# A change to a kernel

A Trainium2 kernel in raw Bass. Each change is traced through the code before it is run; then its result is given, and at the end why.

## The inputs

From the reference program:

~~~python
kernel_name = 'mk_gnn_resnorm_d2_gnn_r8_8beab9'
~~~

The reference program's inputs, by name, type and shape:

~~~text
x: float32 [6250, 128]
src: int32 [100000]
dst: int32 [100000]
edge_attr_16: float32 [100000, 16]
L0_gnn_W1: float32 [272, 128]
L0_gnn_b1: float32 [128]
L0_gnn_W2: float32 [128, 128]
L0_gnn_b2: float32 [128]
L0_gnn_W3: float32 [256, 128]
L0_gnn_b3: float32 [128]
L0_gnn_W4: float32 [128, 128]
L0_gnn_b4: float32 [128]
L1_gnn_eps: float32 []
L1_gnn_W1: float32 [128, 128]
L1_gnn_b1: float32 [128]
L1_gnn_W2: float32 [128, 128]
L1_gnn_b2: float32 [128]
L1_gnn_gamma: float32 [128]
L1_gnn_beta: float32 [128]
~~~

## The kernel

This version passes the check below. Parts that the changes do not touch are left out, as marked.

~~~python
from contextlib import ExitStack
import concourse.bass as bass
from concourse import mybir
ACT = mybir.ActivationFunctionType
ALU = mybir.AluOpType
AX_X = mybir.AxisListType.X
F32 = mybir.dt.float32
I32 = mybir.dt.int32
ds = bass.ds
P = 128
D = 128
FE = 16
CH = 4
GE = CH * P
W = 64
PW = 2 * W
# ... lines 17 to 20 left out
LN_EPS = 1e-5
def done(n):
    return n + 1 + START
def landed(n):
    return 16 * (n + 1) + START
def build(nc, x, src, dst, ef, W1, b1, W2, b2, W3, b3, W4, b4, eps, V1, c1, V2, c2, gamma, beta, out):
    N, E = x.shape[0], src.shape[0]
# ... lines 28 to 30 left out
    NT = -(-N // P)
    NPAD = NT * P
# ... lines 33 to 35 left out
    LAST_ROWS = N - (NT - 1) * P
# ... lines 37 to 41 left out
    A_d = nc.dram_tensor("src_term", (NPAD, D), F32).ap()
    B_d = nc.dram_tensor("dst_term", (NPAD, D), F32).ap()
    x1_d = nc.dram_tensor("layer1_input", (NPAD, D), F32).ap()
    with ExitStack() as ctx:
        def sb(name, shape, dt=F32):
            return ctx.enter_context(nc.sbuf_tensor(name, shape, dt))
# ... lines 48 to 52 left out
            return counters[engine][-1]
        ident = sb("ident", [P, P])
        ones = sb("ones", [P, P])
# ... lines 56 to 63 stand in the diff
        own_rows = sb("own_rows", [P, P // FE])
        w2 = sb("w2", [P, D])
        w2t = sb("w2t", [P, D])
        w3 = sb("w3", [P, 2, D])
        w23 = sb("w23", [P, D])
        cdeg = sb("cdeg", [P, D])
        w4 = sb("w4", [P, D])
        v1 = sb("v1", [P, D])
        v2 = sb("v2", [P, D])
        b1_bc = sb("b1_bc", [P, D])
        b4_bc = sb("b4_bc", [P, D])
        c2_bc = sb("c2_bc", [P, D])
        gamma_bc = sb("gamma_bc", [P, D])
        beta_bc = sb("beta_bc", [P, D])
        b2_col = sb("b2_col", [P, 1])
        b3_col = sb("b3_col", [P, 1])
        c1_col = sb("c1_col", [P, 1])
        one_eps = sb("one_eps", [P, 1])
# ... lines 82 to 99 left out
        xT = sb("xT", [P, NPAD])
        S = sb("S", [P, NPAD])
        T = sb("T", [P, NPAD])
# ... lines 103 to 112 left out
        ef_s = sb("ef_s", [P, 2, 2 * CH * FE])
        oh = sb("oh", [P, 2, 2 * CH, PW])
        pre = sb("pre", [P, 2, CH * D])
# ... lines 116 to 131 stand in the diff
        dst_in = sem("dst_in")
        wef_in = sem("wef_in")
        w_in = sem("w_in")
        x_in = [sem(f"x_in{u}") for u in range(2)]
        A_out = [sem(f"A_out{u}") for u in range(2)]
        gathered0 = [sem(f"gathered0_{s}") for s in range(4)]
# ... lines 138 to 141 left out
        consts = sem("consts")
# ... lines 143 to 172 left out
        staged0 = counter("staged0", "dve")
        ohT_made = counter("ohT_made", "dve")
        oh_made = counter("oh_made", "dve")
# ... lines 176 to 179 left out
        pre_made = counter("pre_made", "dve")
        msg_made = counter("msg_made", "act")
        sums_ps = counter("sums_ps", "pe")
# ... lines 183 to 185 left out
        oh1_made = counter("oh1_made", "dve")
        agg_ps = counter("agg_ps", "pe")
# ... lines 188 to 214 left out
        xt_in = counter("xt_in", "sp")
        upd_ps = counter("upd_ps", "pe")
        hid_made = counter("hid_made", "act")
        hnew_ps = counter("hnew_ps", "pe")
        xb_made = counter("xb_made", "dve")
        v_made = counter("v_made", "dve")
# ... lines 221 to 224 left out
        var_eps_made = counter("var_eps_made", "pool")
        pool_rstd_made = counter("pool_rstd_made", "pool")
        x1_made = counter("x1_made", "dve")
        x1_out = counter("x1_out", "act")
        x1_turned = counter("x1_turned", "pe")
        T_init = counter("T_init", "act")
        x1_in = counter("x1_in", "sp")
        z_ps = counter("z_ps", "pe")
        z_made = counter("z_made", "act")
        r_ps = counter("r_ps", "pe")
        rb_made = counter("rb_made", "dve")
        r_made = counter("r_made", "dve")
# ... lines 237 to 240 left out
        rg_made = counter("rg_made", "dve")
        rh_made = counter("rh_made", "dve")
# ... lines 243 to 247 left out
        o_made = counter("o_made", "dve")
        o_out = counter("o_out", "act")
# ... lines 250 to 268 stand in the diff
                            body(s - lag, slot, (s - lag) // 2)
            first = 2 + reach + reach % 2
            for s in range(first):
                step(s, s % 2, None)
            with eng.Fori(first // 2, loop_to // 2) as half:
# ... lines 274 to 277 left out
        def blocks(eng, *stages):
            def sized(body):
                return lambda b, u, t: body(b, u, t, TAIL if isinstance(b, int) and b == NB else BT)
            skewed(eng, NB + 1, [(lag, sized(body)) for lag, body in stages], NB)
        def at_blocks(**parts):
            return lambda b, u, t, nt: parts[f"b{b}"]() if isinstance(b, int) and f"b{b}" in parts else None
        def pairs(eng, *stages):
            skewed(eng, NPAIR, stages, NPAIR - 2)
        def is_last(k):
# ... lines 287 to 292 stand in the diff
            return isinstance(j, int) and j >= FIRST_ON_POOL
        def either_order(eng, ordered, any_order):
            eng.wait_ge(order_known, 1)
            n = [eng.value_load(misfit_count[0:1, i:i + 1], min_val=0, max_val=P * NPAIR + E) for i in range(2)]
            with eng.If(n[0] + n[1] > 0):
                any_order()
            with eng.Else():
                ordered()
        def all_groups(eng, group, tile=None):
            with eng.Fori(0, NG) as i:
                group(i)
                if tile:
# ... lines 305 to 323 stand in the diff
            return a.rearrange("(a n) -> a n", a=1)
        def col(a):
# ... lines 326 to 328 left out
        def _(sp):
            start_counters(sp, "sp")
            def load_rows(rows, of, s):
                sp.dma_start(rows[:, 0, :], of[0:P * GE].rearrange("(g e) -> g e", e=GE)).then_inc(s, 16)
                sp.dma_start(rows[0:GT - 1, 1, :],
                             of[P * GE:(NG - 1) * GE].rearrange("(g e) -> g e", e=GE)).then_inc(s, 16)
                sp.dma_start(rows[GT - 1:GT, 1, 0:LAST_E], row(of[(NG - 1) * GE:E])).then_inc(s, 16)
                sp.dma_start(rows[GT - 1:GT, 1, LAST_E:GE], row(of[E - (GE - LAST_E):E])).then_inc(s, 16)
            def load_block(b, u, t, nt):
                sp.wait_ge(x_turned, done(b - 2))
                if nt == BT:
                    sp.dma_start(xs[:, u, :, :], x[0:NB * BN, :].rearrange("(n t p) d -> p n t d", t=BT, p=P)
                                 [:, ds(b, 1), :, :].rearrange("p a t d -> p (a t) d")).then_inc(x_in[u], 16)
                else:
                    sp.dma_start(xs[0:LAST_ROWS, u, 0, :], x[NB * BN:N, :]).then_inc(x_in[u], 16)
# ... lines 344 to 355 left out
            def load_pair(k, u, t):
                last = is_last(k)
                sp.wait_ge(ohT_made, done(2 * k - 3))
                for h in range(2):
                    to = dst_bc[(1 - h) * W:(2 - h) * W, u, :]
                    if last and h:
                        sp.dma_start(to[:, 0:LAST_E], row(dst[(NG - 1) * GE:E]).to_broadcast([W, LAST_E])) \
                            .then_inc(dst_bc_in[u], 16)
                        sp.dma_start(to[:, LAST_E:GE], no_dst[:, :]).then_inc(dst_bc_in[u], 16)
                    else:
                        sp.dma_start(to, row(dst[ds((2 * k + h) * GE, GE)]).to_broadcast([W, GE])) \
                            .then_inc(dst_bc_in[u], 16)
                sp.wait_ge(ef_turned, done(k - 2))
                to = ef_s[:, u, :].rearrange("p (h f) -> p h f", h=2)
                if last:
                    e0 = 2 * k * GE
                    sp.dma_start(to[:, 0, :], ef[e0:e0 + GE, :].rearrange("(p j) f -> p (j f)", j=CH)) \
                        .then_inc(ef_in[u], 16)
                    sp.dma_start(to[0:LAST_P, 1, :],
                                 ef[e0 + GE:E, :].rearrange("(p j) f -> p (j f)", j=CH)).then_inc(ef_in[u], 16)
                    sp.dma_start(to[LAST_P:P, 1, :],
                                 ef[0:GE - LAST_E, :].rearrange("(p j) f -> p (j f)", j=CH)) \
                        .then_inc(ef_in[u], 16)
# ... lines 379 to 399 stand in the diff
                    .then_inc(ef_in[0], 16)
# ... lines 401 to 410 stand in the diff
            start_counters(pool, "pool")
            g = nc.gpsimd
            g.memset(ident[:, :], 0.0).then_inc(id_zero, 1)
# ... lines 414 to 419 stand in the diff
                   channel_multiplier=0, allow_small_or_imprecise_dtypes=True)
            g.memset(lo[:, :], 0.0)
# ... lines 422 to 424 left out
            g.affine_select(out=ident[:, :], in_=ident[:, :], compare_op=ALU.not_equal, fill=1.0, base=0,
                            pattern=[[-1, P]], channel_multiplier=1).then_inc(consts, 1)
            g.memset(cdeg[:, :], 0.0)
# ... lines 428 to 430 left out
            for u in range(2):
                for h in range(2):
                    shape = [P, CH, D]
                    g.tensor_tensor(terms_r[:, u, h, :, :], wef[:, :].unsqueeze(1).to_broadcast(shape),
                                    own_rows[:, h * CH:(h + 1) * CH].unsqueeze(2).to_broadcast(shape),
                                    ALU.mult).then_inc(wef_ready, 1)
            g.memset(S[:, :], 0.0)
            g.memset(T[:, :], 0.0).then_inc(zeroed, 1)
            for u in range(2):
                pool.wait_ge(A_out[u], 16 * SLOT_BLOCKS[u])
            def gather_rows(table, slot, indices, gathered):
                for j in range(CH):
                    g.indirect_dma_start(
                        out=gath[:, slot, j * D:(j + 1) * D], out_offset=None, in_=table[0:N, :],
                        in_offset=bass.IndirectOffsetOnAxis(ap=indices[:, j:j + 1], axis=0)).then_inc(gathered, 16)
            def gather_pair(table, staged, gathered, used):
                def body(k, u, t):
                    pool.wait_ge(staged, done(k))
                    pool.nop(nofuse=True)
                    for h in range(2):
                        pool.wait_ge(used, done(2 * k + (h - 4)) if used is pre_made else done(k - 2))
                        pool.nop(nofuse=True)
                        gather_rows(table, 2 * u + h, idx[:, u, h * CH:(h + 1) * CH], gathered[2 * u + h])
                return body
            def rsqrt0(j):
# ... lines 456 to 466 stand in the diff
                pool.wait_ge(any_staged, done(i))
                pool.nop(nofuse=True)
                gather_rows(A_d, 0, idx[:, 0, 0:CH], any_src_in)
                gather_rows(B_d, 1, idx[:, 1, 0:CH], any_dst_in)
            def any_rows(i):
                pool.wait_ge(any1_staged, done(i))
                pool.nop(nofuse=True)
                gather_rows(x1_d, 0, idx[:, 0, 0:CH], any1_x1_in)
            def any_order():
                pool.wait_ge(any_b_out, landed(NT - 1))
                all_groups(pool, any_terms)
                pool.wait_ge(x1_out, landed(NT - 1))
# ... lines 479 to 481 left out
        def _(act):
# ... lines 483 to 486 left out
            act.dma_start(wef[:, :], W1[2 * D:2 * D + FE, :].unsqueeze(0).to_broadcast([P // FE, FE, D])).then_inc(wef_in, 16)
            act.dma_start(b1_bc[:, :], row(b1).to_broadcast([P, D])).then_inc(wab_in, 16)
# ... lines 489 to 497 left out
            for to, of in ((w2[:, :], W2), (w3[:, :, :], W3.rearrange("(h k) n -> k h n", h=2)),
# ... lines 499 to 505 left out
                act.dma_start(to, of).then_inc(w_in, 16)
            def window_x(k, u, t):
                act.wait_ge(ef_turned, done(k - 1))
                for h in range(2):
                    at = act.value_load(bases[0:1, ds(k, 1), 1 + h], min_val=0, max_val=NPAD - W)
                    last = a.copy(xw[:, (1 - h) * W:(2 - h) * W], xT[:, ds(at, W)])
                last.then_inc(xw_made, 1)
            def edge_features(k, u, t):
                act.wait_ge(ef_turned, done(k))
                act.wait_ge(pre_ps, done(2 * k - 3))
                for h in range(2):
                    r = slice(h * W, (h + 1) * W)
                    a.copy(terms_l[r, u, h, :, :], bank[4][r, 0:P].unsqueeze(1).to_broadcast([W, CH, P]))
                    last = a.copy(terms_r[r, u, 1 - h, :, :], bank[4][r, P:2 * P].unsqueeze(1).to_broadcast([W, CH, P]))
                last.then_inc(efT_made, 1)
            def messages(k, u, t):
                for h in range(2):
                    g = 2 * k + h
                    act.wait_ge(pre_made, done(g))
                    act.wait_ge(sums_ps, done(k - 2))
                    a.activation(msg[:, 2 * u + h, :], pre[:, h, :], ACT.Silu).then_inc(msg_made, 1)
            def hidden0(j):
# ... lines 528 to 564 stand in the diff
                act.wait_ge(any_b_ps, done(j))
                a.copy(any_b[:, :], bank[4][:, P:2 * P]).then_inc(any_b_made, 1)
                act.wait_ge(any_b_made, done(j))
                act.dma_start(B_d[tile_cols(j), :], any_b[:, :]).then_inc(any_b_out, 16)
            def any_messages(i):
                act.wait_ge(any_ef_turned, done(i))
                act.wait_ge(any_pre_ps, done(i - 1))
                a.copy(terms_l[0:W, 0, 0, 0, :], bank[4][0:W, 0:P]).then_inc(any_efT_made, 1)
                act.wait_ge(any_pre_made, done(i))
# ... lines 574 to 583 stand in the diff
            start_counters(pe, "pe")
            mm = nc.tensor.matmul
            def turn_rows(rows_f, prep, banks_read, turned):
# ... lines 587 to 589 left out
                for q, n in ((0, P), (1, GT)):
                    for j in range(CH):
                        last = nc.tensor.transpose(
                            bank[6 + q][:, j * P:j * P + n],
                            rows_f[0:n, q, :].rearrange("g (p j) -> g j p", j=CH)[:, j, :], ident[0:n, 0:n])
                last.then_inc(turned, 1)
            pe.wait_ge(consts, 1)
            pe.wait_ge(wab_in, 16 * 2)
            def turn_x(b, u, t, nt):
                pe.wait_ge(x_in[u], 16 * (t + 1))
                pe.wait_ge(xTs_made, done(b - 2))
                for j in range(nt):
                    last = nc.tensor.transpose(bank[u][:, j * P:(j + 1) * P], xs[:, u, j, :], ident[:, :])
                last.then_inc(x_turned, 1)
            def terms(b, u, t, nt):
                pe.wait_ge(xTs_made, done(b))
                pe.wait_ge(A_made, done(b - 2))
                for j in range(nt):
                    last = mm(bank[2 + u][:, j * D:(j + 1) * D], xTs[:, u, j * P:(j + 1) * P], wab[:, 0:D],
# ... lines 609 to 633 left out
            def turn_ef(k, u, t):
# ... lines 635 to 638 left out
                mm(bank[4][:, P:2 * P], xw[:, :], wab[:, D:2 * D], start=True, stop=True).then_inc(ef_turned, 1)
            def pre_sums(k, u, t):
                pe.wait_ge(efT_made, done(k))
                pe.wait_ge(ohT_made, done(2 * k + 1))
                for h in range(2):
                    pe.wait_ge(pre_made, done(2 * k + h - 2))
                    for j in range(CH):
                        last = mm(bank[h][:, j * D:(j + 1) * D], terms_l[:, u, h, j, :], terms_r[:, u, h, j, :],
                                  start=True, stop=True)
                    last.then_inc(pre_ps, 1)
            def message_sums(k, u, t):
                pe.wait_ge(sums_added, done(k - 2))
                for c in range(2 * CH):
                    if c % CH == 0:
                        pe.wait_ge(msg_made, done(2 * k + c // CH))
                    mm(bank[2 + u][:, 0:PW], msg[:, 2 * u + c // CH, c % CH * D:(c % CH + 1) * D], oh[:, u, c, :],
                       start=c == 0, stop=c == 2 * CH - 1)
                mm(bank[2 + u][0:1, PW:2 * PW], deg_col[:, u:u + 1], ident[:, :],
# ... lines 657 to 677 stand in the diff
                for c in range(2 * CH):
                    s = 2 * u + c // CH
                    if c % CH == 0:
                        pe.wait_ge(gathered1[s], 16 * CH * (t + 1))
                    last = mm(bank[2 + u][:, 0:PW], gath[:, s, c % CH * D:(c % CH + 1) * D], oh[:, u, c, :],
                              start=c == 0, stop=c == 2 * CH - 1)
# ... lines 684 to 702 stand in the diff
                mm(bank[4][:, P:2 * P], xw[:, :], wab[:, D:2 * D], start=True, stop=True).then_inc(any_b_ps, 1)
            def any_pre(i):
                pe.wait_ge(any_ef_in, landed(i))
                pe.wait_ge(any_efT_made, done(i - 1))
                nc.tensor.transpose(bank[4][:, 0:P], ef_s[:, 0, :], ident[:, :]).then_inc(any_ef_turned, 1)
                pe.wait_ge(any_efT_made, done(i))
                pe.wait_ge(any_pre_made, done(i - 1))
                mm(bank[0][:, :], terms_l[0:W, 0, 0, 0, :], terms_r[0:W, 0, 0, :, :].rearrange("k j d -> k (j d)"),
# ... lines 711 to 716 left out
            def any_sums(rows, oh_ready, added, summed, n):
                pe.wait_ge(oh_ready, done(n))
                pe.wait_ge(added, done(n - 1))
                for j in range(CH):
                    mm(bank[2][:, 0:P], rows[:, 0, j * D:(j + 1) * D], oh[:, 0, j, :],
                       start=j == 0, stop=j == CH - 1)
                for j in range(CH):
                    last = mm(bank[2][0:1, P:2 * P], ones[:, 0:1], oh[:, 0, j, :], start=j == 0, stop=j == CH - 1)
# ... lines 725 to 739 stand in the diff
            start_counters(dve, "dve")
            ve_ = nc.vector
# ... lines 742 to 748 left out
            def to_float(rows, rows_f, landed, made):
                dve.wait_ge(landed, 16 * 4)
                ve_.tensor_copy(rows_f[:, 0, :], rows[:, 0, :])
                ve_.tensor_copy(rows_f[0:GT, 1, :], rows[0:GT, 1, :]).then_inc(made, 1)
            def keep_A(b, u, t, nt):
# ... lines 754 to 756 left out
                ve_.tensor_tensor(As[:, u, 0:nt, :], bank[2 + u][:, 0:nt * D].rearrange("p (t d) -> p t d", d=D),
                                  b1_bc[:, :].unsqueeze(1).to_broadcast([P, nt, D]), ALU.add).then_inc(A_made, 1)
# ... lines 759 to 762 left out
            def least_dst():
# ... lines 764 to 769 left out
                for q in range(2):
                    last = ve_.tensor_scalar(base_diag[:, q, :], ident[:, :], lo[:, q:q + 1], float(NPAD),
                                             ALU.mult, ALU.min)
                last.then_inc(diag_made, 1)
            def window_bases():
# ... lines 775 to 788 left out
                for h in range(2):
                    last = ve_.tensor_copy(bases[:, :, 1 + h], by_pair[0:1, :, h])
# ... lines 791 to 838 left out
            def one_hots(read, made):
                def body(k, u, t):
                    dve.wait_ge(read, done(k - 2))
                    shape = [P, 2 * CH, PW]
                    ve_.tensor_tensor(oh[:, u, :, :], iota_w[:, :].unsqueeze(1).to_broadcast(shape),
                                      dst_rel[:, ds(k * (2 * CH), 2 * CH)].unsqueeze(2).to_broadcast(shape),
                                      ALU.is_equal).then_inc(made, 1)
                return body
            def windows(k, u, t):
# ... lines 848 to 855 left out
            def source_terms(k, u, t):
                for h in range(2):
# ... lines 858 to 862 left out
                    ve_.tensor_tensor(pre[:, h, :], bank[h][:, :], gath[:, s, :], ALU.add).then_inc(pre_made, 1)
                stage(k + 2, u, staged0)
            def add_sums(k, u, t):
                at, at0, at1 = [dve.value_load(bases[0:1, ds(k, 1), i], min_val=0, max_val=NPAD - (W if i else PW))
                                for i in range(3)]
                dve.wait_ge(sums_ps, done(k))
                dve.wait_ge(sums_added, done(k - 1))
                ve_.tensor_tensor(S[:, ds(at, PW)], S[:, ds(at, PW)], bank[2 + u][:, 0:PW], ALU.add)
                ve_.tensor_tensor(T[0:1, ds(at0, W)], T[0:1, ds(at0, W)],
                                  bank[2 + u][0:1, PW + W:2 * PW], ALU.add).then_inc(deg_added, 1)
                dve.wait_ge(deg_added, done(k))
                ve_.tensor_tensor(T[0:1, ds(at1, W)], T[0:1, ds(at1, W)],
                                  bank[2 + u][0:1, PW:PW + W], ALU.add).then_inc(sums_added, 1)
            def add_neighbours(k, u, t):
                at = dve.value_load(bases[0:1, ds(k, 1), 0], min_val=0, max_val=NPAD - PW)
                dve.wait_ge(agg_ps, done(k))
                dve.wait_ge(agg_added, done(k - 1))
                ve_.tensor_tensor(T[:, ds(at, PW)], T[:, ds(at, PW)], bank[2 + u][:, 0:PW],
                                  ALU.add).then_inc(agg_added, 1)
                stage(k + 2, u, staged1)
# ... lines 883 to 905 stand in the diff
                    dve.wait_ge(pool_rstd_made, done(j - FIRST_ON_POOL))
                    normalise0(j)
                else:
                    norm0(j)
            def norm0(j):
                invert(j, 0, std_made, rstd_made)
                normalise0(j)
# ... lines 913 to 956 stand in the diff
                at = ds(i * CH, CH)
                ve_.tensor_copy(any_rel[:, :], dst_col[:, at]).then_inc(copied, 1)
                ve_.tensor_copy(idx[:, 0, 0:CH], src_col[:, at])
                dve.wait_ge(copied, done(i))
                ve_.tensor_scalar_max(idx[:, 1, 0:CH], any_rel[:, :], 0.0).then_inc(staged, 1)
            def add_tile(w, n, moved, oh_ready, summed, added, layer):
                dve.wait_ge(moved, done(n - 1))
                dve.wait_ge(summed, done(n - 1))
                shape = [P, CH, P]
                ve_.tensor_tensor(oh[:, 0, 0:CH, :], iota_w[:, :].unsqueeze(1).to_broadcast(shape),
                                  any_rel[:, :].unsqueeze(2).to_broadcast(shape),
                                  ALU.is_equal).then_inc(oh_ready, 1)
                dve.wait_ge(oh_ready, done(n))
                ve_.tensor_scalar_add(any_rel[:, :], any_rel[:, :], -float(P)).then_inc(moved, 1)
                dve.wait_ge(summed, done(n))
                at = tile_cols(w)
                if layer == 0:
                    ve_.tensor_tensor(T[0:1, at], T[0:1, at], bank[2][0:1, P:2 * P], ALU.add)
                to = T if layer else S
                ve_.tensor_tensor(to[:, at], to[:, at], bank[2][:, 0:P], ALU.add).then_inc(added, 1)
            def any_terms(i):
# ... lines 978 to 981 left out
                ve_.tensor_tensor(pre[:, 0, :], gath[:, 0, :], gath[:, 1, :], ALU.add).then_inc(any_ab_made, 1)
                dve.wait_ge(any_ab_made, done(i))
                dve.wait_ge(any_pre_ps, done(i))
                ve_.tensor_tensor(pre[:, 0, :], bank[0][:, :], pre[:, 0, :], ALU.add).then_inc(any_pre_made, 1)
            def any_order():
# ... lines 987 to 998 stand in the diff
        'L1_gnn_gamma', 'L1_gnn_beta']
def kernel(**inputs):
# ... lines 1001 to 1015 left out
~~~

## The check

Each version is built for the chip and then run in the instruction-level simulator with its race detector on. The run must end, and the outputs must be finite and agree with the reference within bounds. A version can fail by a data race, a semaphore race, a deadlock, NaN or inf, wrong values, a read of memory that it has not written, or a refusal by the build. The simulator fills memory that was never written with NaN and refuses most reads of bytes that still belong to an earlier tile.

## Change 1, to the kernel above

~~~diff
--- before.py
+++ after.py
@@ -56,8 +56,8 @@
         iota_w = sb("iota_w", [P, PW])
         iota_p = sb("iota_p", [P, 1])
         tile_end = sb("tile_end", [P, NPAIR])
-        mhalf = sb("mhalf", [P, 1])
-        var_eps = sb("var_eps", [P, 1])
+        mhalf = sb("mhalf", [P, 2])
+        var_eps = sb("var_eps", [P, 2])
         eps_col = sb("eps_col", [P, 1])
         wab = sb("wab", [P, 2 * D])
         wef = sb("wef", [P, D])
@@ -116,16 +116,16 @@
         msg = sb("msg", [P, 4, CH * D])
         any_b = sb("any_b", [P, D])
         any_rel = sb("any_rel", [P, CH])
-        xt = sb("xt", [P, D])
-        hid = sb("hid", [P, P])
-        v = sb("v", [P, D])
-        nrm = sb("nrm", [P, 2, D])
-        y = sb("y", [P, D])
-        ot = sb("ot", [P, D])
-        st = sb("st", [P, 2, 6])
-        mv = sb("mv", [P, 2, 2])
-        std = sb("std", [P, 2])
-        rstd = sb("rstd", [P, 2])
+        xt = sb("xt", [P, 2, D])
+        hid = sb("hid", [P, 2 * P])
+        v = sb("v", [P, 2, D])
+        nrm = sb("nrm", [P, 2, 2, D])
+        y = sb("y", [P, 2, D])
+        ot = sb("ot", [P, 2, D])
+        st = sb("st", [P, 2, 2, 6])
+        mv = sb("mv", [P, 2, 2, 2])
+        std = sb("std", [P, 2, 2])
+        rstd = sb("rstd", [P, 2, 2])
         bank = [ctx.enter_context(nc.psum_tensor(f"bank{i}", [P, 512], F32)) for i in range(8)]
         wab_in = sem("wab_in")
         src_in = sem("src_in")
@@ -250,19 +250,19 @@
         def start_counters(eng, name):
             for s in counters.get(name, []):
                 eng.sem_inc(s, START)
-        def of_tile(lag, body):
+        def of_unit(lag, body):
             return lag, body, True
         def skewed(eng, items, stages, loop_to):
             reach = max(stage[0] for stage in stages)
             def step(s, parity, half):
-                for lag, body, *tile in stages:
+                for lag, body, *unit in stages:
                     slot = (parity - lag) % 2
-                    if tile and not slot:
+                    if unit and not slot:
                         if not isinstance(s, int):
                             body(half + (parity - lag) // 2)
-                        elif 0 <= (s - lag) // 2 < NT:
+                        elif 0 <= (s - lag) // 2 < UNITS:
                             body((s - lag) // 2)
-                    elif not tile:
+                    elif not unit:
                         if not isinstance(s, int):
                             body(2 * half + (parity - lag), slot, half + (parity - lag - slot) // 2)
                         elif 0 <= s - lag < items:
@@ -287,6 +287,10 @@
             return isinstance(k, int) and k == NPAIR - 1
         def again(t):
             return not (isinstance(t, int) and t == 0)
+        def tiles(j):
+            return 2 if isinstance(j, int) and j == UNITS - 1 else 1
+        def moved(j):
+            return landed(j + (tiles(j) - 1))
         def last_pair(j):
             return min(2 * j + 3, NPAIR - 1) if isinstance(j, int) else 2 * j + 3
         def rsqrt_on_pool(j):
@@ -305,19 +309,24 @@
                     with eng.Fori(0, NT) as w:
                         tile(w, i * NT + w)
                     eng.nop(nofuse=True)
-        def all_tiles(eng, *bodies):
-            with eng.Fori(0, NT - 1) as j:
+        def all_units(eng, *bodies):
+            with eng.Fori(0, UNITS - 1) as j:
                 for body in bodies:
                     body(j)
             for body in bodies:
-                body(NT - 1)
+                body(UNITS - 1)
+        def each_tile(eng, body):
+            with eng.Fori(0, NT) as j:
+                body(j)
         def cols(b, nt):
             return ds(b * BN, nt * P)
         def tile_cols(j):
             return ds(j * P, P)
-        def tile_rows(array, sbuf, j):
-            rows = LAST_ROWS if isinstance(j, int) and j == NT - 1 else P
-            return array[ds(j * P, rows), :], sbuf[0:rows, :]
+        def unit_cols(j):
+            return ds(j * P, tiles(j) * P)
+        def tile_rows(j):
+            return [(j + t, t, LAST_ROWS if tiles(j) > 1 and t else P) for t in range(tiles(j))]
+        UNITS = NT - 1
         FIRST_ON_POOL = NT - 4
         SLOT_BLOCKS = [NB // 2 + 1, NB // 2]
         def row(a):
@@ -379,21 +388,22 @@
                 else:
                     sp.dma_start(to, ef[ds(2 * k * GE, 2 * GE), :].rearrange("(h p j) f -> p h (j f)", h=2, j=CH)) \
                         .then_inc(ef_in[u], 16)
-            def load_tile0(j):
+            def load_unit0(j):
                 sp.wait_ge(xb_made, done(j - 1))
-                of, to = tile_rows(x, xt, j)
-                sp.dma_start(to, of).then_inc(xt_in, 16)
-            def load_tile1(j):
+                for tile, t, rows in tile_rows(j):
+                    sp.dma_start(xt[0:rows, t, :], x[ds(tile * P, rows), :]).then_inc(xt_in, 16)
+            def load_unit1(j):
                 sp.wait_ge(y_made, done(j - 1))
-                sp.dma_start(xt[:, :], x1_d[tile_cols(j), :]).then_inc(x1_in, 16)
+                for tile, t, _ in tile_rows(j):
+                    sp.dma_start(xt[:, t, :], x1_d[tile_cols(tile), :]).then_inc(x1_in, 16)
             def load_any(i, rows=P):
                 sp.wait_ge(any_ef_turned, done(i - 1))
                 sp.dma_start(ef_s[0:rows, 0, 0:CH * FE], ef[ds(i * GE, rows * CH), :]
                              .rearrange("(p j) f -> p (j f)", j=CH)).then_inc(any_ef_in, 16)
             def ordered():
-                pairs(sp, of_tile(9, load_tile0), (0, load_pair))
+                pairs(sp, of_unit(9, load_unit0), (0, load_pair))
                 sp.wait_ge(x1_out, landed(NT - 1))
-                pairs(sp, of_tile(4, load_tile1))
+                pairs(sp, of_unit(4, load_unit1))
                 sp.wait_ge(o_out, landed(NT - 1))
             def any_order():
                 sp.dma_start(ef_s[:, 0, CH * FE:], ef[0:P * CH, :].rearrange("(p j) f -> p (j f)", j=CH)) \
@@ -401,10 +411,11 @@
                 with sp.Fori(0, NG - 1) as i:
                     load_any(i)
                 load_any(NG - 1, LAST_P)
-                all_tiles(sp, load_tile0)
+                all_units(sp, load_unit0)
                 sp.wait_ge(x1_out, landed(NT - 1))
-                all_tiles(sp, load_tile1)
+                all_units(sp, load_unit1)
                 sp.wait_ge(o_out, landed(NT - 1))
+            sp.wait_ge(consts, 1)
             either_order(sp, ordered, any_order)
         @block.gpsimd
         def _(pool):
@@ -414,6 +425,7 @@
             g.memset(ones[:, :], 1.0)
             g.memset(eps_col[:, :], LN_EPS)
             g.memset(mhalf[:, :], -0.5)
+            g.memset(xt[:, 1, :], 0.0)
             g.iota(iota_w[:, :], [[1, PW]], base=0, channel_multiplier=0, allow_small_or_imprecise_dtypes=True)
             g.iota(iota_p[:, :], [[0, 1]], base=0, channel_multiplier=1, allow_small_or_imprecise_dtypes=True)
             g.iota(tile_end[:, :].rearrange("p (t h) -> p t h", h=2), [[P, NT], [0, 2]], base=-P,
@@ -456,11 +468,12 @@
                 if rsqrt_on_pool(j):
                     pool.wait_ge(mv_made, done(j))
                     pool.nop(nofuse=True)
-                    g.tensor_scalar_add(var_eps[:, :], mv[:, 0, 1:2], LN_EPS).then_inc(var_eps_made, 1)
+                    n = tiles(j)
+                    g.tensor_scalar_add(var_eps[:, 0:n], mv[:, 0, 0:n, 1], LN_EPS).then_inc(var_eps_made, 1)
                     pool.wait_ge(var_eps_made, done(j - FIRST_ON_POOL))
-                    g.tensor_tensor(rstd[:, 0:1], var_eps[:, :], mhalf[:, :], ALU.pow).then_inc(pool_rstd_made, 1)
+                    g.tensor_tensor(rstd[:, 0, 0:n], var_eps[:, 0:n], mhalf[:, 0:n], ALU.pow).then_inc(pool_rstd_made, 1)
             def ordered():
-                pairs(pool, (0, gather_pair(A_d, staged0, gathered0, pre_made)), of_tile(9, rsqrt0))
+                pairs(pool, (0, gather_pair(A_d, staged0, gathered0, pre_made)), of_unit(9, rsqrt0))
                 pool.wait_ge(x1_out, landed(NT - 1))
                 pairs(pool, (0, gather_pair(x1_d, staged1, gathered1, agg_ps)))
             def any_terms(i):
@@ -528,37 +541,40 @@
                 act.wait_ge(w_in, 16 * 13)
                 act.wait_ge(upd_ps, done(j))
                 act.wait_ge(hnew_ps, done(j - 1))
-                a.activation(hid[:, :], bank[5][:, 0:P], ACT.Silu, bias=b3_col[:, :]).then_inc(hid_made, 1)
+                n = tiles(j) * P
+                a.activation(hid[:, 0:n], bank[5][:, 0:n], ACT.Silu, bias=b3_col[:, :]).then_inc(hid_made, 1)
             def std_of(n, variance, used, made):
                 def body(j):
                     act.wait_ge(variance, done(j))
                     act.wait_ge(used, done(j - 1))
                     act.nop(nofuse=True)
-                    a.activation(std[:, n:n + 1], mv[:, n, 1:2], ACT.Sqrt, bias=eps_col[:, :]).then_inc(made, 1)
+                    a.activation(std[:, n, 0:tiles(j)], mv[:, n, 0:tiles(j), 1], ACT.Sqrt, bias=eps_col[:, :]).then_inc(made, 1)
                 return body
             std0 = std_of(0, mv_made, rstd_made, std_made)
             std1 = std_of(0, rmv_made, rinv_made, rstd1_made)
             std2 = std_of(1, ymv_made, yinv_made, ystd_made)
             def store0(j):
                 act.wait_ge(x1_made, done(j))
-                act.dma_start(x1_d[tile_cols(j), :], ot[:, :]).then_inc(x1_out, 16)
+                for tile, t, _ in tile_rows(j):
+                    act.dma_start(x1_d[tile_cols(tile), :], ot[:, t, :]).then_inc(x1_out, 16)
             def start_T(j):
                 act.wait_ge(one_eps_made, 1)
                 act.wait_ge(x1_turned, done(j))
-                a.activation(T[:, tile_cols(j)], bank[7][:, 0:P], ACT.Copy, scale=one_eps[:, :]).then_inc(T_init, 1)
+                a.activation(T[:, unit_cols(j)], bank[7][:, 0:tiles(j) * P], ACT.Copy, scale=one_eps[:, :]).then_inc(T_init, 1)
             def hidden1(j):
                 act.wait_ge(z_ps, done(j))
                 act.wait_ge(r_ps, done(j - 1))
-                a.activation(hid[:, :], bank[5][:, 0:P], ACT.Relu, bias=c1_col[:, :]).then_inc(z_made, 1)
+                n = tiles(j) * P
+                a.activation(hid[:, 0:n], bank[5][:, 0:n], ACT.Relu, bias=c1_col[:, :]).then_inc(z_made, 1)
             def store1(j):
                 act.wait_ge(o_made, done(j))
-                to, of = tile_rows(out, ot, j)
-                act.dma_start(to, of).then_inc(o_out, 16)
+                for tile, t, rows in tile_rows(j):
+                    act.dma_start(out[ds(tile * P, rows), :], ot[0:rows, t, :]).then_inc(o_out, 16)
             def ordered():
-                pairs(act, of_tile(8, hidden0), of_tile(10, store0), of_tile(11, start_T),
+                pairs(act, of_unit(8, hidden0), of_unit(10, store0), of_unit(11, start_T),
                       (1, edge_features), (0, window_x), (2, messages),
-                      of_tile(9, lambda j: None if rsqrt_on_pool(j) else std0(j)))
-                pairs(act, of_tile(4, hidden1), of_tile(4, std1), of_tile(4, std2), of_tile(4, store1))
+                      of_unit(9, lambda j: None if rsqrt_on_pool(j) else std0(j)))
+                pairs(act, of_unit(4, hidden1), of_unit(4, std1), of_unit(4, std2), of_unit(4, store1))
             def any_dst_term(j):
                 act.wait_ge(any_b_out, landed(j - 1))
                 a.copy(xw[:, :], xT[:, tile_cols(j)]).then_inc(any_xw_made, 1)
@@ -574,10 +590,10 @@
                 act.wait_ge(any_ps, done(i * NT - 1))
                 a.activation(msg[:, 0, :], pre[:, 0, :], ACT.Silu).then_inc(any_msg_made, 1)
             def any_order():
-                all_tiles(act, any_dst_term)
+                each_tile(act, any_dst_term)
                 all_groups(act, any_messages)
-                all_tiles(act, hidden0, std0, store0, start_T)
-                all_tiles(act, hidden1, std1, std2, store1)
+                all_units(act, hidden0, std0, store0, start_T)
+                all_units(act, hidden1, std1, std2, store1)
             either_order(act, ordered, any_order)
         @block.tensor
         def _(pe):
@@ -657,21 +673,26 @@
                    start=True, stop=True).then_inc(sums_ps, 1)
             def hidden0(j):
                 pe.wait_ge(hid_made, done(j - 1))
-                at = tile_cols(j)
-                mm(bank[5][:, 0:P], w3[:, 0, :], xT[:, at], start=True, stop=False)
-                mm(bank[5][:, 0:P], w23[:, :], S[:, at], start=False, stop=False)
-                mm(bank[5][:, 0:P], cdeg[:, :], T[:, at], start=False, stop=True).then_inc(upd_ps, 1)
+                at, n = unit_cols(j), tiles(j) * P
+                mm(bank[5][:, 0:n], w3[:, 0, :], xT[:, at], start=True, stop=False)
+                mm(bank[5][:, 0:n], w23[:, :], S[:, at], start=False, stop=False)
+                mm(bank[5][:, 0:n], cdeg[:, :], T[:, at], start=False, stop=True).then_inc(upd_ps, 1)
             def ordered_hidden0(j):
                 pe.wait_ge(sums_added, done(last_pair(j)))
                 hidden0(j)
             def out0(j):
                 pe.wait_ge(hid_made, done(j))
                 pe.wait_ge(v_made, done(j - 1))
-                mm(bank[6][:, 0:D], hid[:, :], w4[:, :], start=True, stop=True).then_inc(hnew_ps, 1)
+                for t in range(tiles(j)):
+                    last = mm(bank[6][:, t * D:(t + 1) * D], hid[:, t * P:(t + 1) * P], w4[:, :],
+                              start=True, stop=True)
+                last.then_inc(hnew_ps, 1)
             def turn_x1(j):
                 pe.wait_ge(x1_made, done(j))
                 pe.wait_ge(T_init, done(j - 1))
-                nc.tensor.transpose(bank[7][:, 0:P], ot[:, :], ident[:, :]).then_inc(x1_turned, 1)
+                for t in range(tiles(j)):
+                    last = nc.tensor.transpose(bank[7][:, t * P:(t + 1) * P], ot[:, t, :], ident[:, :])
+                last.then_inc(x1_turned, 1)
             def neighbour_sums(k, u, t):
                 pe.wait_ge(oh1_made, done(k))
                 pe.wait_ge(agg_added, done(k - 2))
@@ -684,19 +705,22 @@
                 last.then_inc(agg_ps, 1)
             def hidden1(j):
                 pe.wait_ge(z_made, done(j - 1))
-                mm(bank[5][:, 0:P], v1[:, :], T[:, tile_cols(j)], start=True, stop=True).then_inc(z_ps, 1)
+                mm(bank[5][:, 0:tiles(j) * P], v1[:, :], T[:, unit_cols(j)], start=True, stop=True).then_inc(z_ps, 1)
             def ordered_hidden1(j):
                 pe.wait_ge(agg_added, done(last_pair(j)))
                 hidden1(j)
             def out1(j):
                 pe.wait_ge(z_made, done(j))
                 pe.wait_ge(r_made, done(j - 1))
-                mm(bank[6][:, 0:D], hid[:, :], v2[:, :], start=True, stop=True).then_inc(r_ps, 1)
+                for t in range(tiles(j)):
+                    last = mm(bank[6][:, t * D:(t + 1) * D], hid[:, t * P:(t + 1) * P], v2[:, :],
+                              start=True, stop=True)
+                last.then_inc(r_ps, 1)
             def ordered():
                 weight_products()
                 pairs(pe, (1, turn_ef), (2, pre_sums), (3, message_sums),
-                      of_tile(10, turn_x1), of_tile(8, out0), of_tile(7, ordered_hidden0))
-                pairs(pe, of_tile(4, ordered_hidden1), of_tile(4, out1), (0, neighbour_sums))
+                      of_unit(10, turn_x1), of_unit(8, out0), of_unit(7, ordered_hidden0))
+                pairs(pe, of_unit(4, ordered_hidden1), of_unit(4, out1), (0, neighbour_sums))
             def any_dst_term(j):
                 pe.wait_ge(any_xw_made, done(j))
                 pe.wait_ge(any_b_made, done(j - 1))
@@ -725,15 +749,15 @@
                 last.then_inc(summed, 1)
             def any_order():
                 weight_products()
-                all_tiles(pe, any_dst_term)
+                each_tile(pe, any_dst_term)
                 pe.wait_ge(any_b_made, done(NT - 1))
                 pe.wait_ge(ef_in[0], 16)
                 all_groups(pe, any_pre, lambda w, n: any_sums(msg, any_oh_made, any_added, any_ps, n))
                 pe.wait_ge(any_added, done(NG * NT - 1))
-                all_tiles(pe, hidden0, out0, turn_x1)
+                all_units(pe, hidden0, out0, turn_x1)
                 all_groups(pe, any_gathered, lambda w, n: any_sums(gath, any1_oh_made, any1_added, any1_ps, n))
                 pe.wait_ge(any1_added, done(NG * NT - 1))
-                all_tiles(pe, hidden1, out1)
+                all_units(pe, hidden1, out1)
             either_order(pe, ordered, any_order)
         @block.vector
         def _(dve):
@@ -883,23 +907,37 @@
             def stats(j, n, of, read, raw, made):
                 dve.wait_ge(read, done(j))
                 dve.wait_ge(made, done(j - 1))
-                ve_.bn_stats(st[:, n, :], of[:, :]).then_inc(raw, 1)
+                for t in range(tiles(j)):
+                    last = ve_.bn_stats(st[:, n, t, :], of[:, t, :])
+                last.then_inc(raw, 1)
                 dve.wait_ge(raw, done(j))
                 dve.nop(nofuse=True)
-                ve_.bn_aggr(mv[:, n, :], st[:, n, :]).then_inc(made, 1)
+                for t in range(tiles(j)):
+                    last = ve_.bn_aggr(mv[:, n, t, :], st[:, n, t, :])
+                last.then_inc(made, 1)
             def invert(j, n, made, inverted):
                 dve.wait_ge(made, done(j))
-                ve_.reciprocal(rstd[:, n:n + 1], std[:, n:n + 1]).then_inc(inverted, 1)
+                ve_.reciprocal(rstd[:, n, 0:tiles(j)], std[:, n, 0:tiles(j)]).then_inc(inverted, 1)
                 dve.wait_ge(inverted, done(j))
                 dve.nop(nofuse=True)
+            def normalise(j, n, of, made):
+                for t in range(tiles(j)):
+                    last = ve_.tensor_scalar(ot[:, t, :], of[:, t, :], mv[:, n, t, 0:1], rstd[:, n, t:t + 1],
+                                             ALU.subtract, ALU.mult)
+                last.then_inc(made, 1)
+            def of_bank(j):
+                return bank[6][:, 0:tiles(j) * D].rearrange("p (t d) -> p t d", d=D)
+            def every_row(j, row_bc):
+                return row_bc[:, :].unsqueeze(1).to_broadcast([P, tiles(j), D])
             def rows0(j):
-                dve.wait_ge(xt_in, landed(j))
+                n = slice(0, tiles(j))
+                dve.wait_ge(xt_in, moved(j))
                 dve.wait_ge(x1_made, done(j - 1))
-                ve_.scalar_tensor_tensor(out=v[:, :], in0=xt[:, :], scalar=2.0, in1=b4_bc[:, :],
+                ve_.scalar_tensor_tensor(out=v[:, n, :], in0=xt[:, n, :], scalar=2.0, in1=every_row(j, b4_bc),
                                          op0=ALU.mult, op1=ALU.add).then_inc(xb_made, 1)
                 dve.wait_ge(xb_made, done(j))
                 dve.wait_ge(hnew_ps, done(j))
-                ve_.tensor_tensor(v[:, :], bank[6][:, 0:D], v[:, :], ALU.add).then_inc(v_made, 1)
+                ve_.tensor_tensor(v[:, n, :], of_bank(j), v[:, n, :], ALU.add).then_inc(v_made, 1)
                 stats(j, 0, v, v_made, st_made, mv_made)
             def ordered_norm0(j):
                 if rsqrt_on_pool(j):
@@ -913,44 +951,49 @@
             def normalise0(j):
                 dve.wait_ge(x1_out, landed(j - 1))
                 dve.wait_ge(x1_turned, done(j - 1))
-                ve_.tensor_scalar(ot[:, :], v[:, :], mv[:, 0, 0:1], rstd[:, 0:1],
-                                  ALU.subtract, ALU.mult).then_inc(x1_made, 1)
+                normalise(j, 0, v, x1_made)
             def rows1(j):
-                dve.wait_ge(x1_in, landed(j))
-                ve_.tensor_tensor(v[:, :], xt[:, :], c2_bc[:, :], ALU.add).then_inc(rb_made, 1)
+                n = slice(0, tiles(j))
+                dve.wait_ge(x1_in, moved(j))
+                ve_.tensor_tensor(v[:, n, :], xt[:, n, :], every_row(j, c2_bc), ALU.add).then_inc(rb_made, 1)
                 dve.wait_ge(rb_made, done(j))
                 dve.wait_ge(r_ps, done(j))
-                ve_.tensor_tensor(v[:, :], bank[6][:, 0:D], v[:, :], ALU.add).then_inc(r_made, 1)
+                ve_.tensor_tensor(v[:, n, :], of_bank(j), v[:, n, :], ALU.add).then_inc(r_made, 1)
                 stats(j, 0, v, r_made, rst_made, rmv_made)
             def norm1(j):
                 invert(j, 0, rstd1_made, rinv_made)
-                ve_.scalar_tensor_tensor(out=nrm[:, 0, :], in0=v[:, :], scalar=mv[:, 0, 0:1], in1=gamma_bc[:, :],
-                                         op0=ALU.subtract, op1=ALU.mult).then_inc(rg_made, 1)
+                for t in range(tiles(j)):
+                    last = ve_.scalar_tensor_tensor(out=nrm[:, 0, t, :], in0=v[:, t, :], scalar=mv[:, 0, t, 0:1],
+                                                    in1=gamma_bc[:, :], op0=ALU.subtract, op1=ALU.mult)
+                last.then_inc(rg_made, 1)
                 dve.wait_ge(rg_made, done(j))
                 dve.nop(nofuse=True)
-                ve_.scalar_tensor_tensor(out=nrm[:, 1, :], in0=nrm[:, 0, :], scalar=rstd[:, 0:1], in1=beta_bc[:, :],
-                                         op0=ALU.mult, op1=ALU.add).then_inc(rh_made, 1)
+                for t in range(tiles(j)):
+                    last = ve_.scalar_tensor_tensor(out=nrm[:, 1, t, :], in0=nrm[:, 0, t, :],
+                                                    scalar=rstd[:, 0, t:t + 1], in1=beta_bc[:, :],
+                                                    op0=ALU.mult, op1=ALU.add)
+                last.then_inc(rh_made, 1)
                 dve.wait_ge(rh_made, done(j))
                 dve.wait_ge(o_made, done(j - 1))
-                ve_.scalar_tensor_tensor(out=y[:, :], in0=nrm[:, 1, :], scalar=0.0, in1=xt[:, :],
+                n = slice(0, tiles(j))
+                ve_.scalar_tensor_tensor(out=y[:, n, :], in0=nrm[:, 1, n, :], scalar=0.0, in1=xt[:, n, :],
                                          op0=ALU.max, op1=ALU.add).then_inc(y_made, 1)
                 stats(j, 1, y, y_made, yst_made, ymv_made)
             def norm2(j):
                 invert(j, 1, ystd_made, yinv_made)
                 dve.wait_ge(o_out, landed(j - 1))
-                ve_.tensor_scalar(ot[:, :], y[:, :], mv[:, 1, 0:1], rstd[:, 1:2],
-                                  ALU.subtract, ALU.mult).then_inc(o_made, 1)
+                normalise(j, 1, y, o_made)
             def ordered():
                 for u in range(2):
                     stage(u, u, staged0)
                 weight_products()
-                pairs(dve, of_tile(9, rows0), (2, source_terms), (1, windows), (1, one_hots(sums_ps, oh_made)),
-                      (3, add_sums), of_tile(9, ordered_norm0))
+                pairs(dve, of_unit(9, rows0), (2, source_terms), (1, windows), (1, one_hots(sums_ps, oh_made)),
+                      (3, add_sums), of_unit(9, ordered_norm0))
                 for u in range(2):
                     stage(u, u, staged1)
-                dve.wait_ge(T_init, done(NT - 1))
+                dve.wait_ge(T_init, done(UNITS - 1))
                 dve.wait_ge(x1_out, landed(NT - 1))
-                pairs(dve, (0, one_hots(agg_ps, oh1_made)), of_tile(4, rows1), of_tile(4, norm1), of_tile(4, norm2),
+                pairs(dve, (0, one_hots(agg_ps, oh1_made)), of_unit(4, rows1), of_unit(4, norm1), of_unit(4, norm2),
                       (0, add_neighbours))
             def pick(i, before, copied, staged):
                 dve.wait_ge(before, done(i * NT - 1))
@@ -987,12 +1030,12 @@
                 weight_products()
                 all_groups(dve, any_terms, lambda w, n: add_tile(
                     w, n, any_moved, any_oh_made, any_ps, any_added, 0))
-                all_tiles(dve, rows0, norm0)
-                dve.wait_ge(T_init, done(NT - 1))
+                all_units(dve, rows0, norm0)
+                dve.wait_ge(T_init, done(UNITS - 1))
                 dve.wait_ge(x1_out, landed(NT - 1))
                 all_groups(dve, lambda i: pick(i, any1_moved, any1_copied, any1_staged), lambda w, n: add_tile(
                     w, n, any1_moved, any1_oh_made, any1_ps, any1_added, 1))
-                all_tiles(dve, rows1, norm1, norm2)
+                all_units(dve, rows1, norm1, norm2)
             either_order(dve, ordered, any_order)
 _INS = ['x', 'src', 'dst', 'edge_attr_16', 'L0_gnn_W1', 'L0_gnn_b1', 'L0_gnn_W2', 'L0_gnn_b2', 'L0_gnn_W3',
         'L0_gnn_b3', 'L0_gnn_W4', 'L0_gnn_b4', 'L1_gnn_eps', 'L1_gnn_W1', 'L1_gnn_b1', 'L1_gnn_W2', 'L1_gnn_b2',
~~~

### Trace

**1. Hunks in order.**
- Buffers: `mhalf`, `var_eps` become [P,2]. `xt`, `v`, `y`, `ot`, `nrm`, `st`, `mv`, `std`, `rstd` gain a tile axis of 2, and `hid` becomes [P,256].
- `of_tile` becomes `of_unit`, with guard `< UNITS`. New: `tiles`, `moved`, `all_units`, `each_tile`, `unit_cols`, `UNITS = NT - 1`. `tile_rows` is rewritten.
- SP: per-tile loads on `xt_in`/`x1_in`, and a new `sp.wait_ge(consts, 1)`.
- Pool: a memset of `xt[:, 1, :]`, and a wider rsqrt.
- ACT: wider `hid`, `std` and `T`; stores per tile on `x1_out`/`o_out`.
- PE: banks 5, 6 and 7 used to column 256 in the last unit.
- DVE: stats, normalise and row work over the tile axis; `T_init` waited to `done(UNITS - 1)`.

**2. Which unit holds which tile.** `tiles(j)` is 2 only for an integer j equal to NT-2; unit j otherwise is tile j. `tile_rows(NT-2)` gives (NT-2, 0, P) and (NT-1, 1, LAST_ROWS). All NT tiles are covered once.

Can the last unit arrive as a loop variable, and so lose its second tile? `tile_end` is filled by `[[P, NT], [0, 2]]` over NPAIR columns, so NPAIR = 2·NT. The Fori bound is `loop_to // 2` = NT-1, so half reaches NT-2. At lag 4, parity 0, the body gets half-2, at most NT-4. Lag 7 at parity 1 gets at most NT-5, and lag 9 at most NT-6. No loop trip reaches NT-2. The last unit at lag 4 falls on s = 2NT, and at lag 11 on s = 2NT+7. The tail lines 274 to 277 are left out; the guard `0 <= (s - lag) // 2 < UNITS` admits integer NT-2 and stops NT-1. In `all_units` the last body receives the integer `UNITS - 1`.

**3. Names.** `UNITS` is assigned after `skewed` and `tiles` are defined, but both read it when called from the engine blocks, later in `build`. `add_tile` has its own parameter `moved`, which shadows the function only there. `rows0` and `rows1` see the function.

**4. DMA counts.** Does a wait pass with only one of the last two loads landed? Unit 0 waits `moved(0)` = 16+START. A middle unit j waits 16(j+1)+START, one DMA per unit. The last waits `landed(NT-1)` = 16·NT+START, all NT loads. Nobody waits `landed(NT-2)` while both last loads fly; unit NT-3 waits `landed(NT-3)`, and the last load issues only after `xb_made` (or `y_made`) reaches `done(NT-3)`. The Trainium skill's DMA page warns that two DMAs sharing a semaphore make intermediate values meaningless; here only the full sum is used. `x1_out` and `o_out` also total NT stores, matching `landed(NT-1)`. `normalise0(NT-2)` waits `landed(NT-3)`, the NT-2 earlier stores.

**5. Compute counters.** `T_init` is now incremented once per unit, NT-1 times, and both printed DVE waits ask `done(UNITS - 1)` = NT-1+START. Final waits on any compute counter at NT-1 would hang; the printed `any_b_made, done(NT - 1)` belongs to `any_dst_term`, which `each_tile` still runs NT times on both ACT and PE. No stale one appears in the printed lines.

**6. Dependence of the doubled unit on the pairs.** Does unit NT-2 read tile NT-1 before its sums are finished? `last_pair(NT-2)` = min(2NT-1, NPAIR-1) = 2NT-1, the very last pair. So `ordered_hidden0` waits for every `sums_added`. It sits at s = 2NT+3, and `message_sums` of the last pair at s = 2NT+2: no cycle. In layer 1 `ordered_hidden1` falls at s = 2NT, after `neighbour_sums(2NT-1)`. `T` columns from `unit_cols(NT-2)` end at NT·P = NPAD, in bounds.

**7. Padding rows of the last tile.** The last load writes only `xt[0:LAST_ROWS, 1, :]`, yet `rows0` reads 128 partitions of slot 1. Slot 1 has no earlier tile, so a read of memory that it has not written threatens. `g.memset(xt[:, 1, :], 0.0)` writes it, before the `affine_select` that increments `consts`. Each Q7 core goes through Pool instructions in order, and the GPSIMD page says completion needs all eight cores, so the increment follows the memset on every core. `sp.wait_ge(consts, 1)` precedes `either_order`, hence every `xt` load; DVE reads after `xt_in`. This orders memset, DMA and read, and the select needs nothing from SP in the printed lines. In layer 1 all 128 rows are loaded from `x1_d`, whose NPAD rows were stored in full from `ot[:, t, :]`. `store1` writes only `rows` of `out`.

**8. PSUM.** Bank 5 takes 256 fp32 columns, half its 512. Its three matmuls form one group. In bank 6 two `start=True` matmuls write disjoint columns; the second clears bits, but neither accumulates afterwards, so data stays. Bank 7 gets two fp32 transposes the same way. Reuse: `out0` waits `v_made`, `hidden0` waits `hid_made`, `turn_x1` waits `T_init`; the increments ride on the last matmul, and matmuls complete in program order by the TensorE page. Readers start after that one increment, so no PE write meets a DVE or ACT read. Of the other users of these banks, `turn_rows` is printed and runs before the pairs; the rest are in left-out lines.

**9. Rsqrt on Pool.** Units NT-4 to NT-2 give indices 0 to 2 in `var_eps_made` and `pool_rstd_made`. In the last, n = 2: `mv[:, 0, 0:2, 1]` is [P,2] with step 2, `var_eps[:, 0:2]`, `mhalf[:, 0:2]` and `rstd[:, 0, 0:2]` match. `mhalf` is filled over both columns. All operands are SBUF, and each core works its own partitions. `rstd` is not overwritten early: Pool waits `mv_made(j)`, and `rows0(j)` first waited `x1_made(j-1)`.

**10. DVE and ACT shapes.** `v[:, n, :]`, `of_bank(j)` and `every_row` are all [P, tiles, D]. Only one PSUM input appears in each add. The `bn_stats` outputs are six wide at `st[:, n, t, :]`, the `bn_aggr` outputs two wide. Increments sit on the second of two instructions in a FIFO engine; each dependent read waits on it, for example `dve.wait_ge(raw, done(j))` before `bn_aggr`. `hid[:, 0:256]` is written by ACT after `hnew_ps`/`r_ps` of the preceding unit, and both halves are read by `out0`/`out1`.

**11. Slot reuse between layers.** Does `rows1(0)` overwrite `v` or norm2 overwrite `ot` early? DVE waits `x1_out, landed(NT - 1)` and `T_init`, which cover the stores and the transposes of both slots. `load_unit1` also follows `x1_out`. Within layer 1, `y_made(j-1)` guards `xt` and `o_out` guards `ot`.

**12. Space.** Growth is about 3.7 KiB a partition; the total cannot be formed since many buffers are unseen.

**13. Weighing.** No certain fault emerged. The riskiest new access is the read of `xt[LAST_ROWS:P, 1, :]`, closed by the memset with `sp.wait_ge(consts, 1)`. What remains open is left-out bank users, left-out counts and the space total. The forecast is a pass.

Verdict before the run: it passes the check (chance of passing: 85 in 100).

### Result

The version passed the check.

## Why change 1 passed

A near version read memory that it had not written, or went out of bounds:

~~~text
RuntimeError: Attempt to read data for sbuf tensor xt (id: 71) accessed memory that's partially uninitialized
~~~

From that version to this one:

~~~diff
--- before.py
+++ after.py
@@ -416,4 +416,5 @@
                 all_units(sp, load_unit1)
                 sp.wait_ge(o_out, landed(NT - 1))
+            sp.wait_ge(consts, 1)
             either_order(sp, ordered, any_order)
         @block.gpsimd
@@ -425,5 +426,5 @@
             g.memset(eps_col[:, :], LN_EPS)
             g.memset(mhalf[:, :], -0.5)
-            g.memset(mv[:, :, :, :], 1.0)
+            g.memset(xt[:, 1, :], 0.0)
             g.iota(iota_w[:, :], [[1, PW]], base=0, channel_multiplier=0, allow_small_or_imprecise_dtypes=True)
             g.iota(iota_p[:, :], [[0, 1]], base=0, channel_multiplier=1, allow_small_or_imprecise_dtypes=True)
@@ -468,7 +469,8 @@
                     pool.wait_ge(mv_made, done(j))
                     pool.nop(nofuse=True)
-                    g.tensor_scalar_add(var_eps[:, :], mv[:, 0, :, 1], LN_EPS).then_inc(var_eps_made, 1)
+                    n = tiles(j)
+                    g.tensor_scalar_add(var_eps[:, 0:n], mv[:, 0, 0:n, 1], LN_EPS).then_inc(var_eps_made, 1)
                     pool.wait_ge(var_eps_made, done(j - FIRST_ON_POOL))
-                    g.tensor_tensor(rstd[:, 0, :], var_eps[:, :], mhalf[:, :], ALU.pow).then_inc(pool_rstd_made, 1)
+                    g.tensor_tensor(rstd[:, 0, 0:n], var_eps[:, 0:n], mhalf[:, 0:n], ALU.pow).then_inc(pool_rstd_made, 1)
             def ordered():
                 pairs(pool, (0, gather_pair(A_d, staged0, gathered0, pre_made)), of_unit(9, rsqrt0))
~~~

The weak place is the second tile of the last unit. Only `xt[0:rows, t, :]` is loaded there, with `LAST_ROWS` for t = 1, while `rows0` reads `xt[:, n, :]` on all 128 partitions. No earlier tile ever uses that slot in layer 0. Before this change the single `xt` was filled in full by earlier tiles, so the short last load left old but written rows below it.

`g.memset(xt[:, 1, :], 0.0)` writes those rows. It precedes the Pool instruction that increments `consts`, and `sp.wait_ge(consts, 1)` holds every `xt` load behind it, so the load cannot be overwritten by the memset. DVE reads after `moved(j)`.

The near version had a memset of `mv` in that place and no wait. Its run stopped on `sbuf tensor xt` as "partially uninitialized". The message names no instruction; the likely reader is `rows0` in the last unit, since layer 1 loads all 128 rows from `x1_d`. The deciding rule, that bytes must be written before they are read, comes from the check and the message. The memset without the wait was not run.

On a chip. No chip run of this version is shown, and a pass in the simulator leaves that open.

The trace in hindsight. Step 7 decided it: it asked who writes the rows of slot 1 past `LAST_ROWS` and closed on the memset and the wait on `consts`; the near version's message confirms that those rows needed a writer. Step 12 is false: "about 3.7 KiB"; the printed shapes grow by 3584 + 88 = 3672 bytes, 3.59 KiB. The other counts hold on recounting: the last unit falls on step 2NT at lag 4, `last_pair(NT-2)` is 2NT-1, and `T_init` has NT-1 increments. Steps 2, 5 and 8 partly rested on left-out lines (the loop tail, other counts, other users of the banks), and step 12 on an unseen total. The pass settles the space total by the build, and the other doubts for the branch of `either_order` that the simulator ran.

To carry over. When a change gives the partial last tile a buffer slot of its own, check who writes the rows that its short load skips before a full-partition read, and, where the fill also writes the rows that are loaded, that the fill is ordered before the load.
